# A change to a kernel

A Trainium2 kernel in raw Bass. Each change is traced through the code before it is run; then its result is given, and at the end why.

## The inputs

From the reference program:

~~~python
kernel_name = 'mk_rec_standalone_d1_rec_r8_f21417'
_drawn_inputs = setup_inputs
def setup_inputs(seed: int=0):
    np.random.seed(seed)
    _w = jnp.asarray
    def _rec_inputs():
        import jax
        import jax.numpy as jnp
        _rk = jax.random.key(seed)
        r_user_item_matrix = jax.random.uniform(jax.random.fold_in(_rk, 1), (2048, 750), jnp.float32, 0.0, 1)
        r_user_emb = -2.51807e-05 + 0.0199885 * jax.random.normal(jax.random.fold_in(_rk, 2), (2048, 64), jnp.float32)
        return (r_user_item_matrix, r_user_emb)
    r_user_item_matrix, r_user_emb = _rec_inputs()
    def _L0_rec_setup():
        import jax, jax.numpy as jnp
        import numpy as np
        U, I, F, H = (1000, 750, 128, 64)
        key = jax.random.key(seed)
        ks = jax.random.split(key, 7)
        return {'user_item_matrix': jax.random.uniform(ks[0], (U, I), dtype=jnp.float32), 'item_feature_matrix': jax.random.normal(ks[1], (I, F), dtype=jnp.float32), 'user_emb': jax.random.normal(ks[2], (U, H), dtype=jnp.float32) * 0.02, 'feat_w': jax.random.normal(ks[3], (F, H), dtype=jnp.float32) * (1.0 / np.sqrt(F)), 'feat_b': jax.random.normal(ks[4], (H,), dtype=jnp.float32) * 0.01, 'gcn_w': jax.random.normal(ks[5], (H, H), dtype=jnp.float32) * (1.0 / np.sqrt(H)), 'gcn_b': jax.random.normal(ks[6], (H,), dtype=jnp.float32) * 0.01}
    _L0_rec_all = _L0_rec_setup()
    _L0_rec_in = {k: v for k, v in _L0_rec_all.items() if k in ('item_feature_matrix', 'feat_w', 'feat_b', 'gcn_w', 'gcn_b')}
    del _L0_rec_all
    return {'r_user_item_matrix': r_user_item_matrix, 'r_user_emb': r_user_emb, 'L0_rec_item_feature_matrix': _L0_rec_in['item_feature_matrix'], 'L0_rec_feat_w': _L0_rec_in['feat_w'], 'L0_rec_feat_b': _L0_rec_in['feat_b'], 'L0_rec_gcn_w': _L0_rec_in['gcn_w'], 'L0_rec_gcn_b': _L0_rec_in['gcn_b']}
def setup_inputs(seed=0):
    import zlib
    import numpy as np
    out = dict(_drawn_inputs(seed))
    spreads = {}
    factors = {}
    for name, (base, spread) in spreads.items():
        noise = np.random.default_rng([zlib.crc32(name.encode()), seed]).standard_normal(out[name].shape)
        drawn = base * np.exp(spread * noise) if base else spread * noise
        out[name] = jnp.asarray(drawn.astype(out[name].dtype))
    for name, factor in factors.items():
        out[name] = (out[name] * factor).astype(out[name].dtype)
    return out
~~~

## The kernel

This version passes the check below.

~~~python
from contextlib import ExitStack
import concourse.bass as bass
from concourse import mybir
def lightgcn_scores(
    nc: bass.Bass,
    ratings: bass.AP,
    ratings_T: bass.AP,
    weights_emb_T: bass.AP,
    item_feat_T: bass.AP,
    small: bass.AP,
    scores: bass.AP,
):
    f32 = mybir.dt.float32
    ALU, ACT, AX = mybir.AluOpType, mybir.ActivationFunctionType, mybir.AxisListType
    P = 128
    USERS, ITEMS = ratings.shape
    H = 64
    TILES = USERS // P
    PAIRS = TILES // 2
    CH = 6
    IC = ITEMS // CH
    HALF = ITEMS // 2
    ONE = 32
    WIDE = ITEMS // 3
    EARLY, LATE = 4, TILES - 2
    LOADS = [(0, 1), (1, 1), (2, 1), (3, 1), (4, 2), (6, 2), (8, 2)] + [(t, 1) for t in range(10, TILES)]
    GROUPS = [(0,), (1,), (2, 3), (4, 5), (6,), (7,)]
    FLOOR = 1e-8
    R_dram = ratings.rearrange("(p t) i -> p t i", p=P)
    Y_dram = scores.rearrange("(p t) i -> p t i", p=P)
    Y_rows = scores.rearrange("(p t) i -> p (t i)", p=P)
    group_of = [next(g for g, pairs in enumerate(GROUPS) if j in pairs) for j in range(PAIRS)]
    def column_of(j):
        g = group_of[j]
        before = sum(len(GROUPS[k]) for k in range(g % 2, g, 2))
        return (before + GROUPS[g].index(j)) * P
    def load_of(t):
        return next(n for n, (first, k) in enumerate(LOADS) if first <= t < first + k)
    with ExitStack() as ctx:
        def sb(name, shape, dt=f32):
            return ctx.enter_context(nc.sbuf_tensor(name, shape, dt))
        def sem(name):
            return ctx.enter_context(nc.semaphore(name))
        R = sb("R", [P, TILES, ITEMS])
        RT = sb("RT", [P, PAIRS, CH, 2, P])
        Y = sb("Y", [P, TILES * ITEMS])
        S = sb("S", [P, small.shape[1]])
        ident, fwT, gb_row = S[:, 0:P], S[0:H, P:2 * P], S[:, 2 * P:2 * P + H]
        gb, fb = S[:, 2 * P + H:2 * P + H + 1], S[:, 2 * P + H + 1:2 * P + H + 2]
        WET = sb("WET", [P, P + PAIRS * P])
        WD, ET = WET[:, 0:P], WET[:, P:].rearrange("p (j n) -> p j n", j=PAIRS)
        FT = sb("FT", [P, ITEMS])
        zeros = sb("zeros", [P, 1], mybir.dt.bfloat16)
        ones = sb("ones", [P, ONE])
        FW = sb("FW", [P, H + 1])
        EW = sb("EW", [P, PAIRS, 2, H])
        XT = sb("XT", [P, HALF])
        half_neg = sb("half_neg", [P, TILES])
        rsum = sb("rsum", [P, TILES])
        rdeg = sb("rdeg", [P, TILES])
        du = sb("du", [P, TILES])
        sdeg = sb("sdeg", [P, TILES])
        duEW = sb("duEW", [P, TILES, H])
        bS = sb("bS", [P, TILES, H])
        Q = sb("Q", [P, TILES, H])
        csum = sb("csum", [3 * ONE, WIDE])
        cdeg = sb("cdeg", [IC, CH])
        di = sb("di", [IC, CH])
        Z = sb("Z", [IC, CH, H])
        V1 = sb("V1", [P, HALF])
        V2 = sb("V2", [P, HALF])
        V3 = sb("V3", [P, HALF])
        Vo = sb("Vo", [P, HALF])
        Vs = sb("Vs", [P, HALF])
        U = sb("U", [P, PAIRS, P])
        PB = [ctx.enter_context(nc.psum_tensor(f"PB{i}", [P, 512], f32)) for i in range(8)]
        B_U, B_G, B_X, B_CS, B_DI, B_CT, B_XT = (0, 1), 2, 3, 4, 5, 6, 7
        SLOTS = [(4, 5), (6, 7), (2, 3)]
        s_zeros, s_ones, s_half = sem("s_zeros"), sem("s_ones"), sem("s_half")
        s_small, s_feat = sem("s_small"), sem("s_feat")
        s_ET = [sem("s_ETa"), sem("s_ETb")]
        s_R = [sem(f"s_R{n}") for n in range(len(LOADS))]
        s_RT = [sem(f"s_RT{j}") for j in range(PAIRS)]
        s_fw_mm, s_fw, s_EW_mm, s_EW = (sem(f"s_{n}") for n in ("fw_mm", "fw", "EW_mm", "EW"))
        s_rsum, s_rdeg, s_du, s_duEW = (sem(f"s_{n}") for n in ("rsum", "rdeg", "du", "duEW"))
        s_sdeg, s_bS, s_Q, s_QP = (sem(f"s_{n}") for n in ("sdeg", "bS", "Q", "QP"))
        s_part, s_cs_mm, s_csum, s_ct, s_cdeg = (sem(f"s_{n}") for n in ("part", "cs_mm", "csum", "ct", "cdeg"))
        s_di, s_DI, s_Z = sem("s_di"), sem("s_DI"), sem("s_Z")
        s_X_mm, s_X, s_XT = sem("s_X_mm"), sem("s_X"), sem("s_XT")
        s_G, s_V1, s_V2, s_V3, s_Vo, s_Vs = (sem(f"s_{n}") for n in ("G", "V1", "V2", "V3", "Vo", "Vs"))
        s_U_mm, s_U = sem("s_U_mm"), sem("s_U")
        s_S = [sem("s_SA"), sem("s_SB")]
        s_Y = [sem("s_YA"), sem("s_YB")]
        s_stored = sem("s_stored")
        block = ctx.enter_context(nc.Block())
        def part(j):
            return Y[:, (8 + j) * ITEMS:(9 + j) * ITEMS]
        @block.sync
        def _(sp):
            half = P + PAIRS // 2 * P
            def load(n):
                t, k = LOADS[n]
                sp.dma_start(R[:, t:t + k, :], R_dram[:, t:t + k, :]).then_inc(s_R[n], 16)
            sp.dma_start(WET[:, 0:half], weights_emb_T[:, 0:half]).then_inc(s_ET[0], 16)
            load(0)
            load(1)
            sp.dma_start(WET[:, half:], weights_emb_T[:, half:]).then_inc(s_ET[1], 16)
            sp.dma_start(S[:, :], small).then_inc(s_small, 16)
            load(2)
            load(3)
            sp.dma_start(FT[:, :], item_feat_T).then_inc(s_feat, 16)
            for n in range(4, len(LOADS)):
                load(n)
            for j in range(PAIRS):
                sp.dma_start(RT[:, j, :, :, :], ratings_T[j]).then_inc(s_RT[j], 16)
            for j in range(PAIRS - 2):
                for s in range(2):
                    sp.wait_ge(s_Y[s], 2 * j + 2)
                sp.dma_start(Y_dram[:, 2 * j:2 * j + 2, :],
                             Y[:, 2 * j * ITEMS:(2 * j + 2) * ITEMS]).then_inc(s_stored, 16)
            for j in (PAIRS - 2, PAIRS - 1):
                first, middle = 2 * j * ITEMS, 2 * j * ITEMS + HALF
                for s in range(2):
                    sp.wait_ge(s_Y[s], 2 * j + 1)
                    at = first + 3 * HALF * s
                    sp.dma_start(Y_rows[:, at:at + HALF], Y[:, at:at + HALF]).then_inc(s_stored, 16)
                if j < PAIRS - 1:
                    for s in range(2):
                        sp.wait_ge(s_Y[s], 2 * j + 2)
                    sp.dma_start(Y_rows[:, middle:middle + ITEMS], Y[:, middle:middle + ITEMS]).then_inc(s_stored, 16)
            sp.wait_ge(s_Y[1], 2 * PAIRS)
            sp.dma_start(Y_rows[:, middle + HALF:middle + ITEMS],
                         Y[:, middle + HALF:middle + ITEMS]).then_inc(s_stored, 16)
            sp.wait_ge(s_stored, 16 * (PAIRS + 5))
        def scores_out(j, x, s):
            at = (2 * j + s) * ITEMS + (s ^ x) * HALF
            return Y[:, at:at + HALF]
        @block.scalar
        def _(act):
            for t in range(TILES):
                act.wait_ge(s_R[load_of(t)], 16)
                if t >= 8:
                    act.wait_ge(s_rsum, t - 7)
                nc.scalar.activation(Y[:, t % 8 * ITEMS:(t % 8 + 1) * ITEMS], R[:, t, :], ACT.Identity,
                                     accum_out=rsum[:, t:t + 1]).then_inc(s_rsum, 1)
            def propagated(g):
                first, k = GROUPS[g][0], len(GROUPS[g])
                at = column_of(first)
                act.wait_ge(s_U_mm, g + 1)
                nc.scalar.copy(U[:, first:first + k, :],
                               PB[B_U[g % 2]][:, at:at + k * P].rearrange("p (j u) -> p j u", u=P)).then_inc(s_U, 1)
            def evict(j, x):
                n = 2 * j + x
                act.wait_ge(s_S[0], n + 1)
                nc.scalar.activation(scores_out(j, x, 0), PB[SLOTS[n % 3][0]][:, 0:HALF], ACT.Copy,
                                     scale=du[:, 2 * j:2 * j + 1]).then_inc(s_Y[0], 1)
            act.wait_ge(s_du, PAIRS)
            act.wait_ge(s_rsum, TILES)
            propagated(0)
            act.wait_ge(s_V3, 1)
            nc.scalar.activation(Vo[:, :], V3[:, :], ACT.Identity, bias=gb).then_inc(s_Vo, 1)
            propagated(1)
            evict(0, 0)
            evict(0, 1)
            propagated(2)
            for j in (1, 2):
                evict(j, 0)
                evict(j, 1)
            propagated(3)
            for j in (3, 4):
                evict(j, 0)
                evict(j, 1)
            propagated(4)
            evict(5, 0)
            evict(5, 1)
            evict(6, 0)
            propagated(5)
            evict(6, 1)
            evict(7, 0)
            evict(7, 1)
            at = (TILES - 2) * ITEMS + HALF
            act.wait_ge(s_Y[0], 2 * PAIRS)
            nc.scalar.dma_start(Y_rows[:, at:at + HALF], Y[:, at:at + HALF]).then_inc(s_stored, 16)
        @block.gpsimd
        def _(pool):
            nc.gpsimd.memset(half_neg[:, :], -0.5).then_inc(s_half, 1)
            pool.wait_ge(s_half, 1)
            def inverse_roots(j):
                both = slice(2 * j, 2 * j + 2)
                pool.wait_ge(s_rsum, 2 * j + 2)
                nc.gpsimd.tensor_scalar(rdeg[:, both], rsum[:, both], 1.0, FLOOR, ALU.add, ALU.max).then_inc(s_rdeg, 1)
                pool.wait_ge(s_rdeg, j + 1)
                nc.gpsimd.tensor_tensor(du[:, both], rdeg[:, both], half_neg[:, 0:2], ALU.pow).then_inc(s_du, 1)
            def scaled(j):
                both = slice(2 * j, 2 * j + 2)
                pool.wait_ge(s_du, j + 1)
                pool.wait_ge(s_EW, j // 4 + 1)
                nc.gpsimd.tensor_tensor(duEW[:, both, :], EW[:, j, :, :], du[:, both].unsqueeze(2)
                                        .to_broadcast([P, 2, H]), ALU.mult).then_inc(s_duEW, 1)
            def degrees_scaled(n):
                tiles = slice(8 * n, 8 * n + 8)
                pool.wait_ge(s_du, 4 * n + 4)
                nc.gpsimd.tensor_tensor(sdeg[:, tiles], rdeg[:, tiles], du[:, tiles], ALU.mult).then_inc(s_sdeg, 1)
            def biased(tiles):
                nc.gpsimd.tensor_tensor(bS[:, tiles, :], gb_row.unsqueeze(1).to_broadcast([P, 8, H]),
                                        sdeg[:, tiles].unsqueeze(2).to_broadcast([P, 8, H]),
                                        ALU.mult).then_inc(s_bS, 1)
                pool.wait_ge(s_bS, 1)
                nc.gpsimd.tensor_tensor(Q[:, tiles, :], bS[:, tiles, :], duEW[:, tiles, :],
                                        ALU.add).then_inc(s_QP, 1)
            for j in range(4):
                inverse_roots(j)
                scaled(j)
            degrees_scaled(0)
            for j in range(4, PAIRS - 1):
                inverse_roots(j)
                scaled(j)
            inverse_roots(PAIRS - 1)
            pool.wait_ge(s_cdeg, 1)
            nc.gpsimd.tensor_tensor(di[:, :], cdeg[:, :], half_neg[0:IC, 0:CH], ALU.pow).then_inc(s_di, 1)
            scaled(PAIRS - 1)
            degrees_scaled(1)
            pool.wait_ge(s_small, 16)
            pool.wait_ge(s_sdeg, 2)
            pool.wait_ge(s_duEW, PAIRS)
            biased(slice(8, 16))
        @block.vector
        def _(dve):
            nc.vector.memset(zeros[:, :], 0.0).then_inc(s_zeros, 1)
            nc.vector.memset(ones[:, :], 1.0).then_inc(s_ones, 1)
            for k in range(2):
                dve.wait_ge(s_EW_mm, k + 1)
                nc.vector.tensor_copy(EW[:, 4 * k:4 * k + 4, :, :],
                                      PB[B_U[k]][:, :].rearrange("p (j s h) -> p j s h", s=2, h=H)).then_inc(s_EW, 1)
            dve.wait_ge(s_fw_mm, 1)
            nc.vector.tensor_copy(FW[:, :], PB[B_X][:, 0:H + 1]).then_inc(s_fw, 1)
            dve.wait_ge(s_X_mm, 1)
            dve.wait_ge(s_fw, 1)
            nc.vector.tensor_scalar(XT[:, :], PB[B_X][:, 0:HALF], FW[:, H:H + 1], None, ALU.add).then_inc(s_X, 1)
            for j in range(EARLY // 2, LATE // 2):
                for t in (2 * j, 2 * j + 1):
                    dve.wait_ge(s_R[load_of(t)], 16)
                nc.vector.reduce_sum(part(j - EARLY // 2), R[:, 2 * j:2 * j + 2, :].rearrange("p t i -> p i t"),
                                     AX.X).then_inc(s_part, 1)
            dve.wait_ge(s_small, 16)
            dve.wait_ge(s_sdeg, 1)
            dve.wait_ge(s_duEW, 4)
            for t in range(8):
                nc.vector.scalar_tensor_tensor(out=Q[:, t, :], in0=gb_row, scalar=sdeg[:, t:t + 1],
                                               in1=duEW[:, t, :], op0=ALU.mult, op1=ALU.add).then_inc(s_Q, 1)
            dve.wait_ge(s_cs_mm, 1)
            nc.vector.tensor_scalar(csum[:, :], PB[B_CS][0:3 * ONE, 0:WIDE], 1.0, FLOOR,
                                    ALU.add, ALU.max).then_inc(s_csum, 1)
            dve.wait_ge(s_ct, 1)
            nc.vector.tensor_copy(cdeg[:, :].rearrange("p (a k) -> p a k", k=2),
                                  PB[B_CT][0:IC, 0:2 * P].rearrange("p (k a r) -> p a k r", k=2, r=ONE)[:, 0:3, :, 0]
                                  ).then_inc(s_cdeg, 1)
            dve.wait_ge(s_di, 1)
            dve.wait_ge(s_XT, 1)
            nc.vector.tensor_tensor(Z[:, :, :].rearrange("p (b c) h -> p c b h", b=2),
                                    PB[B_XT][0:IC, 0:CH * H].rearrange("p (c b h) -> p c b h", b=2, h=H),
                                    di[:, :].rearrange("p (b c) -> p c b", b=2).unsqueeze(3)
                                    .to_broadcast([IC, CH // 2, 2, H]), ALU.mult).then_inc(s_Z, 1)
            dve.wait_ge(s_DI, 1)
            dve.wait_ge(s_X, 1)
            nc.vector.tensor_tensor(V1[:, :], PB[B_DI][:, 0:HALF], XT[:, :], ALU.mult).then_inc(s_V1, 1)
            dve.wait_ge(s_V1, 1)
            dve.wait_ge(s_G, 1)
            nc.vector.tensor_tensor(V2[:, :], PB[B_G][:, 0:HALF], V1[:, :], ALU.add).then_inc(s_V2, 1)
            dve.wait_ge(s_V2, 1)
            nc.vector.tensor_tensor(V3[:, :], PB[B_DI][:, 0:HALF], V2[:, :], ALU.mult).then_inc(s_V3, 1)
            dve.wait_ge(s_V3, 1)
            dve.wait_ge(s_small, 16)
            for s in range(2):
                own, other = slice(H * s, H * s + H), slice(H - H * s, 2 * H - H * s)
                nc.vector.tensor_scalar(Vs[other, :], V3[own, :], gb[own, :], None, ALU.add).then_inc(s_Vs, 1)
            dve.wait_ge(s_du, PAIRS)
            for j in range(PAIRS):
                for x in range(2):
                    n = 2 * j + x
                    dve.wait_ge(s_S[1], n + 1)
                    nc.vector.tensor_scalar(scores_out(j, x, 1), PB[SLOTS[n % 3][1]][:, 0:HALF],
                                            du[:, 2 * j + 1:2 * j + 2], None, ALU.mult).then_inc(s_Y[1], 1)
        @block.tensor
        def _(pe):
            def warm(columns):
                nc.tensor.matmul(PB[B_XT][:, 0:columns], zeros[:, :].to_broadcast([P, P]),
                                 zeros[:, :].to_broadcast([P, columns]), start=True, stop=True)
            def embed(k):
                pe.wait_ge(s_ET[0], 16)
                pe.wait_ge(s_ET[k], 16)
                for n in range(4):
                    last = nc.tensor.matmul(PB[B_U[k]][:, P * n:P * n + P], ET[:, 4 * k + n, :], WD,
                                            start=True, stop=True, skip_group_check=True)
                last.then_inc(s_EW_mm, 1)
            def feature_weights():
                pe.wait_ge(s_small, 16)
                nc.tensor.matmul(PB[B_X][:, 0:H], fwT, WD[0:H, 0:H], start=True, stop=True, skip_group_check=True)
                for b in range(2):
                    rows = slice(H * b, H * b + H)
                    last = nc.tensor.matmul(PB[B_X][rows, H:H + 1], WD[rows, rows], fb[rows, :],
                                            start=True, stop=True, skip_group_check=True)
                last.then_inc(s_fw_mm, 1)
            def aggregate(j, halves=(0, 1)):
                pe.wait_ge(s_duEW, j + 1)
                for t in (2 * j + s for s in halves):
                    pe.wait_ge(s_R[load_of(t)], 16)
                    for b in range(2):
                        last = nc.tensor.matmul(PB[B_G][H * b:H * b + H, 0:HALF], duEW[:, t, :],
                                                R[:, t, b * HALF:(b + 1) * HALF],
                                                start=(t == 0), stop=(t == TILES - 1))
                if j == PAIRS - 1:
                    last.then_inc(s_G, 1)
            def column_sums(source, first=False, final=False):
                for a in range(3):
                    last = nc.tensor.matmul(PB[B_CS][ONE * a:ONE * a + ONE, 0:WIDE], ones[:, :],
                                            source[:, WIDE * a:WIDE * a + WIDE], start=first, stop=final)
                if final:
                    last.then_inc(s_cs_mm, 1)
            def column_sums_of_part(n):
                pe.wait_ge(s_part, n + 1)
                column_sums(part(n))
            def column_sums_of_tile(t):
                pe.wait_ge(s_R[load_of(t)], 16)
                column_sums(R[:, t, :], first=(t == 0), final=(t == TILES - 1))
            def column_sums_by_item():
                pe.wait_ge(s_csum, 1)
                for k in range(2):
                    last = nc.tensor.transpose(PB[B_CT][0:IC, P * k:P * k + 3 * ONE], csum[:, IC * k:IC * k + IC],
                                               ident[0:3 * ONE, 0:3 * ONE])
                last.then_inc(s_ct, 1)
            def features():
                pe.wait_ge(s_feat, 16)
                pe.wait_ge(s_fw, 1)
                for b in range(2):
                    last = nc.tensor.matmul(PB[B_X][H * b:H * b + H, 0:HALF], FW[:, 0:H],
                                            FT[:, b * HALF:(b + 1) * HALF], start=True, stop=True)
                last.then_inc(s_X_mm, 1)
            def features_by_item():
                pe.wait_ge(s_X, 1)
                for c in range(CH // 2):
                    last = nc.tensor.transpose(PB[B_XT][0:IC, c * P:(c + 1) * P], XT[:, c * IC:(c + 1) * IC], ident)
                last.then_inc(s_XT, 1)
            def item_scales():
                pe.wait_ge(s_di, 1)
                for c in range(CH // 2):
                    for b in range(2):
                        k = CH // 2 * b + c
                        last = nc.tensor.matmul(PB[B_DI][H * b:H * b + H, c * IC:(c + 1) * IC],
                                                di[:, k:k + 1].to_broadcast([IC, H]), ident[0:IC, 0:IC],
                                                start=True, stop=True, skip_group_check=True)
                last.then_inc(s_DI, 1)
            def users_own(j):
                pe.wait_ge(s_EW, 2)
                if j < 4:
                    pe.wait_ge(s_Q, 2 * j + 2)
                else:
                    pe.wait_ge(s_QP, 1)
                nc.tensor.matmul(PB[B_U[group_of[j] % 2]][:, column_of(j):column_of(j) + P],
                                 Q[:, 2 * j:2 * j + 2, :].rearrange("p s h -> p (s h)"), ident,
                                 start=(j < 2), stop=False, is_transpose=True, skip_group_check=True)
            def propagate(g):
                pairs = GROUPS[g]
                first, k = pairs[0], len(pairs)
                bank, at = PB[B_U[g % 2]], column_of(first)
                if g >= 2:
                    pe.wait_ge(s_U, g - 1)
                for j in pairs:
                    if j >= 4:
                        users_own(j)
                    pe.wait_ge(s_RT[j], 16)
                for c in range(CH):
                    for s in range(2):
                        last = nc.tensor.matmul(bank[H * s:H * s + H, at:at + k * P], Z[:, c, :],
                                                RT[0:IC, first:first + k, c, s, :],
                                                start=False, stop=(c == CH - 1), skip_group_check=True)
                last.then_inc(s_U_mm, 1)
            def score(j, units=(0, 1)):
                pe.wait_ge(s_U, group_of[j] + 1)
                for x in units:
                    n = 2 * j + x
                    if n == 0:
                        pe.wait_ge(s_Vo, 1)
                    if n == 1:
                        pe.wait_ge(s_Vs, 2)
                    for s in range(2):
                        if n >= 3:
                            pe.wait_ge(s_Y[s], n - 2)
                        rows = slice(H * s, H * s + H)
                        nc.tensor.matmul(PB[SLOTS[n % 3][s]][:, 0:HALF], U[rows, j, :],
                                         (Vs if x else Vo)[rows, :], start=True, stop=True).then_inc(s_S[s], 1)
            pe.wait_ge(s_zeros, 1)
            for _ in range(8):
                warm(4 * P)
            embed(0)
            pe.wait_ge(s_ones, 1)
            column_sums_of_tile(0)
            column_sums_of_tile(1)
            embed(1)
            feature_weights()
            column_sums_of_tile(2)
            aggregate(0)
            column_sums_of_tile(3)
            features()
            aggregate(1)
            features_by_item()
            for j in range(2, 5):
                column_sums_of_part(j - 2)
                aggregate(j)
            column_sums_of_part(3)
            aggregate(5, (0,))
            column_sums_of_tile(TILES - 2)
            column_sums_of_part(4)
            column_sums_of_tile(TILES - 1)
            aggregate(5, (1,))
            column_sums_by_item()
            aggregate(6)
            for j in range(4):
                users_own(j)
            item_scales()
            aggregate(PAIRS - 1)
            pe.wait_ge(s_Z, 1)
            propagate(0)
            propagate(1)
            score(0)
            propagate(2)
            score(1)
            score(2)
            propagate(3)
            score(3)
            score(4)
            propagate(4)
            score(5)
            score(6, (0,))
            propagate(5)
            score(6, (1,))
            score(7)
def kernel(r_user_item_matrix, r_user_emb, L0_rec_item_feature_matrix, L0_rec_feat_w, L0_rec_feat_b,
           L0_rec_gcn_w, L0_rec_gcn_b):
    import numpy as np
    import concourse.bacc as bacc
    from concourse.bass_utils import run_bass_kernel_spmd
    ratings, emb, feats, feat_w, feat_b, gcn_w, gcn_b = (
        np.asarray(a) for a in (r_user_item_matrix, r_user_emb, L0_rec_item_feature_matrix, L0_rec_feat_w,
                                L0_rec_feat_b, L0_rec_gcn_w, L0_rec_gcn_b))
    users, items = ratings.shape
    hidden = emb.shape[1]
    by_tile = ratings.reshape(128, 8, 2, 6, items // 6)
    ratings_T = np.zeros((8, 128, 6, 2, 128), dtype=ratings.dtype)
    ratings_T[:, 0:items // 6] = by_tile.transpose(1, 4, 3, 2, 0)
    emb_T = emb.reshape(128, 8, 2, hidden).transpose(2, 3, 1, 0).reshape(2 * hidden, users // 2)
    weights = np.zeros((2 * hidden, 2 * hidden), dtype=ratings.dtype)
    weights[0:hidden, 0:hidden] = weights[hidden:, hidden:] = gcn_w
    weights_emb_T = np.concatenate([weights, emb_T], axis=1)
    small = np.zeros((128, 2 * 128 + hidden + 2), dtype=ratings.dtype)
    small[:, 0:128] = np.eye(128)
    small[0:hidden, 128:256] = feat_w.T
    small[:, 256:256 + hidden] = np.tile(gcn_b, (128, 1))
    small[:, 256 + hidden] = np.tile(gcn_b, 2)
    small[:, 257 + hidden] = np.tile(feat_b, 2)
    arrays = {"ratings": ratings, "ratings_T": ratings_T, "weights_emb_T": weights_emb_T, "item_feat_T": feats.T, "small": small}
    arrays = {name: np.ascontiguousarray(a) for name, a in arrays.items()}
    nc = bacc.Bacc("TRN2", target_bir_lowering=False, num_devices=1)
    args = [nc.dram_tensor(name, a.shape, mybir.dt.from_np(a.dtype), kind="ExternalInput").ap()
            for name, a in arrays.items()]
    out = nc.dram_tensor("scores", (users, items), mybir.dt.float32, kind="ExternalOutput").ap()
    lightgcn_scores(nc, *args, out)
    result = run_bass_kernel_spmd(nc, [arrays], core_ids=[0])
    return result.results[0]["scores"]
~~~

## The check

Each version is built for the chip and then run in the instruction-level simulator with its race detector on. The run must end, and the outputs must be finite and agree with the reference within bounds. A version can fail by a data race, a semaphore race, a deadlock, NaN or inf, wrong values, a read of memory that it has not written, or a refusal by the build. The simulator fills memory that was never written with NaN and refuses most reads of bytes that still belong to an earlier tile.

## Change 1, to the kernel above

~~~diff
--- before.py
+++ after.py
@@ -8,6 +8,7 @@
     weights_emb_T: bass.AP,
     item_feat_T: bass.AP,
     small: bass.AP,
+    item_places: bass.AP,
     scores: bass.AP,
 ):
     f32 = mybir.dt.float32
@@ -21,9 +22,9 @@
     IC = ITEMS // CH
     HALF = ITEMS // 2
     ONE = 32
-    WIDE = ITEMS // 3
+    STRIPES, STEP = P // ONE, IC // 4
     EARLY, LATE = 4, TILES - 2
-    LOADS = [(0, 1), (1, 1), (2, 1), (3, 1), (4, 2), (6, 2), (8, 2)] + [(t, 1) for t in range(10, TILES)]
+    LOADS = [(t, 1) for t in range(TILES)]
     GROUPS = [(0,), (1,), (2, 3), (4, 5), (6,), (7,)]
     FLOOR = 1e-8
     R_dram = ratings.rearrange("(p t) i -> p t i", p=P)
@@ -63,10 +64,11 @@
         duEW = sb("duEW", [P, TILES, H])
         bS = sb("bS", [P, TILES, H])
         Q = sb("Q", [P, TILES, H])
-        csum = sb("csum", [3 * ONE, WIDE])
-        cdeg = sb("cdeg", [IC, CH])
-        di = sb("di", [IC, CH])
-        Z = sb("Z", [IC, CH, H])
+        spread = sb("spread", [P, IC])
+        csum = sb("csum", [P, CH, ONE])
+        cdeg = sb("cdeg", [P, CH])
+        di = sb("di", [P, CH])
+        Z = sb("Z", [P, CH, H])
         V1 = sb("V1", [P, HALF])
         V2 = sb("V2", [P, HALF])
         V3 = sb("V3", [P, HALF])
@@ -74,7 +76,7 @@
         Vs = sb("Vs", [P, HALF])
         U = sb("U", [P, PAIRS, P])
         PB = [ctx.enter_context(nc.psum_tensor(f"PB{i}", [P, 512], f32)) for i in range(8)]
-        B_U, B_G, B_X, B_CS, B_DI, B_CT, B_XT = (0, 1), 2, 3, 4, 5, 6, 7
+        B_U, B_G, B_X, B_CS, B_DI, B_XT = (0, 1), 2, 3, 4, 5, 7
         SLOTS = [(4, 5), (6, 7), (2, 3)]
         s_zeros, s_ones, s_half = sem("s_zeros"), sem("s_ones"), sem("s_half")
         s_small, s_feat = sem("s_small"), sem("s_feat")
@@ -84,7 +86,8 @@
         s_fw_mm, s_fw, s_EW_mm, s_EW = (sem(f"s_{n}") for n in ("fw_mm", "fw", "EW_mm", "EW"))
         s_rsum, s_rdeg, s_du, s_duEW = (sem(f"s_{n}") for n in ("rsum", "rdeg", "du", "duEW"))
         s_sdeg, s_bS, s_Q, s_QP = (sem(f"s_{n}") for n in ("sdeg", "bS", "Q", "QP"))
-        s_part, s_cs_mm, s_csum, s_ct, s_cdeg = (sem(f"s_{n}") for n in ("part", "cs_mm", "csum", "ct", "cdeg"))
+        s_part, s_cs_mm, s_csum, s_cdeg = (sem(f"s_{n}") for n in ("part", "cs_mm", "csum", "cdeg"))
+        s_spread, s_duEW_last = sem("s_spread"), sem("s_duEW_last")
         s_di, s_DI, s_Z = sem("s_di"), sem("s_DI"), sem("s_Z")
         s_X_mm, s_X, s_XT = sem("s_X_mm"), sem("s_X"), sem("s_XT")
         s_G, s_V1, s_V2, s_V3, s_Vo, s_Vs = (sem(f"s_{n}") for n in ("G", "V1", "V2", "V3", "Vo", "Vs"))
@@ -111,6 +114,7 @@
             sp.dma_start(FT[:, :], item_feat_T).then_inc(s_feat, 16)
             for n in range(4, len(LOADS)):
                 load(n)
+            sp.dma_start(spread[:, :], item_places).then_inc(s_spread, 16)
             for j in range(PAIRS):
                 sp.dma_start(RT[:, j, :, :, :], ratings_T[j]).then_inc(s_RT[j], 16)
             for j in range(PAIRS - 2):
@@ -217,12 +221,12 @@
                 scaled(j)
             inverse_roots(PAIRS - 1)
             pool.wait_ge(s_cdeg, 1)
-            nc.gpsimd.tensor_tensor(di[:, :], cdeg[:, :], half_neg[0:IC, 0:CH], ALU.pow).then_inc(s_di, 1)
-            scaled(PAIRS - 1)
+            nc.gpsimd.tensor_tensor(di[:, :], cdeg[:, :], half_neg[:, 0:CH], ALU.pow).then_inc(s_di, 1)
             degrees_scaled(1)
             pool.wait_ge(s_small, 16)
             pool.wait_ge(s_sdeg, 2)
-            pool.wait_ge(s_duEW, PAIRS)
+            pool.wait_ge(s_duEW, PAIRS - 1)
+            pool.wait_ge(s_duEW_last, 1)
             biased(slice(8, 16))
         @block.vector
         def _(dve):
@@ -245,22 +249,27 @@
             dve.wait_ge(s_small, 16)
             dve.wait_ge(s_sdeg, 1)
             dve.wait_ge(s_duEW, 4)
-            for t in range(8):
-                nc.vector.scalar_tensor_tensor(out=Q[:, t, :], in0=gb_row, scalar=sdeg[:, t:t + 1],
-                                               in1=duEW[:, t, :], op0=ALU.mult, op1=ALU.add).then_inc(s_Q, 1)
+            def own(tiles):
+                for t in tiles:
+                    nc.vector.scalar_tensor_tensor(out=Q[:, t, :], in0=gb_row, scalar=sdeg[:, t:t + 1],
+                                                   in1=duEW[:, t, :], op0=ALU.mult, op1=ALU.add).then_inc(s_Q, 1)
+            own(range(0, 4))
             dve.wait_ge(s_cs_mm, 1)
-            nc.vector.tensor_scalar(csum[:, :], PB[B_CS][0:3 * ONE, 0:WIDE], 1.0, FLOOR,
-                                    ALU.add, ALU.max).then_inc(s_csum, 1)
-            dve.wait_ge(s_ct, 1)
-            nc.vector.tensor_copy(cdeg[:, :].rearrange("p (a k) -> p a k", k=2),
-                                  PB[B_CT][0:IC, 0:2 * P].rearrange("p (k a r) -> p a k r", k=2, r=ONE)[:, 0:3, :, 0]
-                                  ).then_inc(s_cdeg, 1)
+            nc.vector.transpose(csum[:, :, :].rearrange("p k q -> p (k q)"),
+                                PB[B_CS][:, 0:CH * ONE]).then_inc(s_csum, 1)
+            dve.wait_ge(s_csum, 1)
+            nc.vector.tensor_scalar(cdeg[:, :], csum[:, :, 0], 1.0, FLOOR, ALU.add, ALU.max).then_inc(s_cdeg, 1)
+            last = slice(TILES - 2, TILES)
+            dve.wait_ge(s_du, PAIRS)
+            nc.vector.tensor_tensor(duEW[:, last, :], EW[:, PAIRS - 1, :, :], du[:, last].unsqueeze(2)
+                                    .to_broadcast([P, 2, H]), ALU.mult).then_inc(s_duEW_last, 1)
             dve.wait_ge(s_di, 1)
             dve.wait_ge(s_XT, 1)
             nc.vector.tensor_tensor(Z[:, :, :].rearrange("p (b c) h -> p c b h", b=2),
-                                    PB[B_XT][0:IC, 0:CH * H].rearrange("p (c b h) -> p c b h", b=2, h=H),
+                                    PB[B_XT][:, 0:CH * H].rearrange("p (c b h) -> p c b h", b=2, h=H),
                                     di[:, :].rearrange("p (b c) -> p c b", b=2).unsqueeze(3)
-                                    .to_broadcast([IC, CH // 2, 2, H]), ALU.mult).then_inc(s_Z, 1)
+                                    .to_broadcast([P, CH // 2, 2, H]), ALU.mult).then_inc(s_Z, 1)
+            own(range(4, 8))
             dve.wait_ge(s_DI, 1)
             dve.wait_ge(s_X, 1)
             nc.vector.tensor_tensor(V1[:, :], PB[B_DI][:, 0:HALF], XT[:, :], ALU.mult).then_inc(s_V1, 1)
@@ -301,9 +310,11 @@
                     last = nc.tensor.matmul(PB[B_X][rows, H:H + 1], WD[rows, rows], fb[rows, :],
                                             start=True, stop=True, skip_group_check=True)
                 last.then_inc(s_fw_mm, 1)
-            def aggregate(j, halves=(0, 1)):
-                pe.wait_ge(s_duEW, j + 1)
-                for t in (2 * j + s for s in halves):
+            def aggregate(j):
+                pe.wait_ge(s_duEW, min(j + 1, PAIRS - 1))
+                if j == PAIRS - 1:
+                    pe.wait_ge(s_duEW_last, 1)
+                for t in (2 * j, 2 * j + 1):
                     pe.wait_ge(s_R[load_of(t)], 16)
                     for b in range(2):
                         last = nc.tensor.matmul(PB[B_G][H * b:H * b + H, 0:HALF], duEW[:, t, :],
@@ -312,9 +323,10 @@
                 if j == PAIRS - 1:
                     last.then_inc(s_G, 1)
             def column_sums(source, first=False, final=False):
-                for a in range(3):
-                    last = nc.tensor.matmul(PB[B_CS][ONE * a:ONE * a + ONE, 0:WIDE], ones[:, :],
-                                            source[:, WIDE * a:WIDE * a + WIDE], start=first, stop=final)
+                chunks = source.rearrange("p (k i) -> p k i", k=CH)
+                for a in range(STRIPES):
+                    last = nc.tensor.matmul(PB[B_CS][ONE * a:ONE * a + ONE, 0:CH * ONE], ones[:, :],
+                                            chunks[:, :, STEP * a:STEP * a + ONE], start=first, stop=final)
                 if final:
                     last.then_inc(s_cs_mm, 1)
             def column_sums_of_part(n):
@@ -323,12 +335,6 @@
             def column_sums_of_tile(t):
                 pe.wait_ge(s_R[load_of(t)], 16)
                 column_sums(R[:, t, :], first=(t == 0), final=(t == TILES - 1))
-            def column_sums_by_item():
-                pe.wait_ge(s_csum, 1)
-                for k in range(2):
-                    last = nc.tensor.transpose(PB[B_CT][0:IC, P * k:P * k + 3 * ONE], csum[:, IC * k:IC * k + IC],
-                                               ident[0:3 * ONE, 0:3 * ONE])
-                last.then_inc(s_ct, 1)
             def features():
                 pe.wait_ge(s_feat, 16)
                 pe.wait_ge(s_fw, 1)
@@ -339,15 +345,18 @@
             def features_by_item():
                 pe.wait_ge(s_X, 1)
                 for c in range(CH // 2):
-                    last = nc.tensor.transpose(PB[B_XT][0:IC, c * P:(c + 1) * P], XT[:, c * IC:(c + 1) * IC], ident)
+                    chunk = XT[:, c * IC:(c + 1) * IC]
+                    stripes = bass.AP(chunk.tensor, chunk.offset, [list(chunk.ap[0]), [STEP, STRIPES], [1, ONE]])
+                    last = nc.tensor.transpose(PB[B_XT][:, c * P:(c + 1) * P], stripes, ident)
                 last.then_inc(s_XT, 1)
             def item_scales():
                 pe.wait_ge(s_di, 1)
+                pe.wait_ge(s_spread, 16)
                 for c in range(CH // 2):
                     for b in range(2):
                         k = CH // 2 * b + c
                         last = nc.tensor.matmul(PB[B_DI][H * b:H * b + H, c * IC:(c + 1) * IC],
-                                                di[:, k:k + 1].to_broadcast([IC, H]), ident[0:IC, 0:IC],
+                                                di[:, k:k + 1].to_broadcast([P, H]), spread[:, :],
                                                 start=True, stop=True, skip_group_check=True)
                 last.then_inc(s_DI, 1)
             def users_own(j):
@@ -366,13 +375,13 @@
                 if g >= 2:
                     pe.wait_ge(s_U, g - 1)
                 for j in pairs:
-                    if j >= 4:
+                    if j >= 2:
                         users_own(j)
                     pe.wait_ge(s_RT[j], 16)
                 for c in range(CH):
                     for s in range(2):
                         last = nc.tensor.matmul(bank[H * s:H * s + H, at:at + k * P], Z[:, c, :],
-                                                RT[0:IC, first:first + k, c, s, :],
+                                                RT[:, first:first + k, c, s, :],
                                                 start=False, stop=(c == CH - 1), skip_group_check=True)
                 last.then_inc(s_U_mm, 1)
             def score(j, units=(0, 1)):
@@ -404,21 +413,17 @@
             features()
             aggregate(1)
             features_by_item()
-            for j in range(2, 5):
+            for j in range(2, 6):
                 column_sums_of_part(j - 2)
                 aggregate(j)
-            column_sums_of_part(3)
-            aggregate(5, (0,))
             column_sums_of_tile(TILES - 2)
             column_sums_of_part(4)
             column_sums_of_tile(TILES - 1)
-            aggregate(5, (1,))
-            column_sums_by_item()
             aggregate(6)
-            for j in range(4):
+            for j in range(2):
                 users_own(j)
+            aggregate(PAIRS - 1)
             item_scales()
-            aggregate(PAIRS - 1)
             pe.wait_ge(s_Z, 1)
             propagate(0)
             propagate(1)
@@ -447,7 +452,12 @@
     hidden = emb.shape[1]
     by_tile = ratings.reshape(128, 8, 2, 6, items // 6)
     ratings_T = np.zeros((8, 128, 6, 2, 128), dtype=ratings.dtype)
-    ratings_T[:, 0:items // 6] = by_tile.transpose(1, 4, 3, 2, 0)
+    item_places = np.zeros((128, items // 6), dtype=ratings.dtype)
+    item_of = np.arange(items // 6)
+    stripe = np.minimum(item_of // 31, 3)
+    place = 32 * stripe + item_of - 31 * stripe
+    ratings_T[:, place] = by_tile.transpose(1, 4, 3, 2, 0)
+    item_places[place, item_of] = 1
     emb_T = emb.reshape(128, 8, 2, hidden).transpose(2, 3, 1, 0).reshape(2 * hidden, users // 2)
     weights = np.zeros((2 * hidden, 2 * hidden), dtype=ratings.dtype)
     weights[0:hidden, 0:hidden] = weights[hidden:, hidden:] = gcn_w
@@ -458,7 +468,8 @@
     small[:, 256:256 + hidden] = np.tile(gcn_b, (128, 1))
     small[:, 256 + hidden] = np.tile(gcn_b, 2)
     small[:, 257 + hidden] = np.tile(feat_b, 2)
-    arrays = {"ratings": ratings, "ratings_T": ratings_T, "weights_emb_T": weights_emb_T, "item_feat_T": feats.T, "small": small}
+    arrays = {"ratings": ratings, "ratings_T": ratings_T, "weights_emb_T": weights_emb_T, "item_feat_T": feats.T, "small": small,
+              "item_places": item_places}
     arrays = {name: np.ascontiguousarray(a) for name, a in arrays.items()}
     nc = bacc.Bacc("TRN2", target_bir_lowering=False, num_devices=1)
     args = [nc.dram_tensor(name, a.shape, mybir.dt.from_np(a.dtype), kind="ExternalInput").ap()
~~~

### Trace

1. Hunks in order.
   - New argument `item_places`.
   - `STRIPES, STEP = P // ONE, IC // 4` = 4, 31. `LOADS` becomes 16 single tiles.
   - `spread` [128,125] is added. `csum` becomes [128,6,32]. `cdeg`, `di` and `Z` grow to 128 partitions.
   - `B_CT` (bank 6) and `s_ct` go. `s_spread` and `s_duEW_last` come.
   - Sync queue: one more load, of `spread`.
   - Pool: `scaled(PAIRS - 1)` is removed and the waits become 7 plus `s_duEW_last`.
   - Vector: `own` is split in two, a block transpose of bank 4 is added, `cdeg` comes from `csum`, `duEW[:, 14:16]` is made here, and `Z` spans 128 rows.
   - Tensor: four-stripe column sums, a striped transpose to bank 7, `item_scales` over `spread`, later `users_own(2)` and `users_own(3)`, a new order.
   - Host: `place`, `ratings_T`, `item_places`.

2. Do the stripes cover every item? They start at 0, 31, 62, 93 and are 32 long: 0..31, 31..62, 62..93, 93..124. The last index, 124, is inside the 125-wide chunk. On the host, item 0 goes to place 0, item 30 to 30, item 31 to 32, item 62 to 64, item 93 to 96 and item 124 to 127. Places 31, 63 and 95 hold duplicates, and their rows of `ratings_T` and `item_places` stay zero. `ratings_T[:, place]` has shape (8,125,6,2,128), as has the transposed right side. All rows are defined.

3. Arguments: the dictionary ends with `small`, `item_places`, then `out`. The signature ends with `small, item_places, scores`. They agree.

4. Column sums. `chunks[:, :, STEP * a:STEP * a + ONE]` is [128,6,32], 192 columns, into `PB[B_CS][32a:32a+32, 0:192]`. That is below 512 columns. A flat output against a two-level moving operand also occurs in `propagate` with k = 2. Is an output at partition 96 legal for a = 3? The Trainium skill (TensorE) gives output starts 0/32/64/96 for column tiles, and M = 32 fits the last one. `start` on tile 0 clears bank 4 in one quadrant per stripe, so no stripe clears another's bits. Tiles 0..3, parts 0..4 (tiles 4..13), 14 and 15 each enter once. Tile 15 is issued last with `final` and raises `s_cs_mm`. The counts hold.

5. `nc.vector.transpose` reads [128,192] fp32 of bank 4, fully written, after `s_cs_mm`. The skill describes the DVE transpose as independent 32×32 blocks. Block (a,k) gives csum[32a+q, k, r] = PB4[32a+r, 32k+q], the sum for item 31a+q of chunk k, equal for every r. Reading `csum[:, :, 0]` therefore gives the right value at place 32a+q. Both sizes divide by 32. Is a PSUM source legal? One skill table names SBUF → SBUF for this path, while the PSUM page lets VectorE read any dtype. The output is fp32 in SBUF. The access page supports it; a small doubt about the builder remains.

6. `cdeg` reads `csum` behind `dve.wait_ge(s_csum, 1)`, so the same-engine dependency is fenced. The +1 and the floor moved here. `di` on Pool waits for `s_cdeg`, and `half_neg[:, 0:CH]` is [128,6]. Duplicate rows hold real sums, so `di` is finite everywhere.

7. `features_by_item` builds `[list(chunk.ap[0]), [STEP, STRIPES], [1, ONE]]`: partitions from dim 0, then 4 × 32 = 128 stationary columns, maximum 3·31+31 = 124. The partition step stays one row, which the SBUF page requires. Overlapping reads do no harm. Output [128,128] at columns 0, 128, 256 of bank 7 fills the 384 columns that `Z` reads. Row 32a+q holds item 31a+q, with columns b·64+h, matching the `p c b h` view and `di` as `(b c)`. The open point is whether the transpose helper accepts a three-dimensional input. 4·32 matches the 128 output rows, and no printed line refuses it.

8. `item_scales`: `di[:, k:k+1]` broadcast [128,64] against `spread` [128,125]. Each column of `spread` has a single 1, so the product is di at that item's place. Zero times a finite duplicate adds nothing. `spread` is loaded whole and `pe.wait_ge(s_spread, 16)` precedes the read. Columns end at 375.

9. `propagate` contracts 128 rows of `Z` and `RT`. The `RT` load covers all 128 partitions and its padding is zero, so duplicates contribute nothing. `s_RT[j]` guards it.

10. `duEW[:, 14:16]` on Vector waits `s_du` ≥ 8 but has no wait on `s_EW`. Is its read of `EW` ordered after Vector's own copy? Pool's `scaled(4)` waits for `s_EW` ≥ 2 before Pool reaches `inverse_roots(7)`, which makes `s_du` 8. So `s_du` ≥ 8 implies the second copy completed. Ordered through Pool.
   Readers: `aggregate(7)` and `biased` both wait on `s_duEW_last`. `s_duEW` now ends at 7, after `scaled(6)`. The waits are min(j+1, 7), 7 and 4, all reachable.

11. Is there a cycle? Tensor reaches tile 15's sums needing `s_part` 5 and `s_duEW` 6. Pool gives 7 before waiting on `s_cdeg`. Vector then makes `csum`, `cdeg` and `duEW_last`, needing only `s_rsum` 16 through Pool. Tensor's `aggregate(6)` needs 7. `users_own(0)` and `users_own(1)` need `s_Q` 2 and 4, and `own(range(0, 4))` gives 4 earlier. `aggregate(7)` follows, then `item_scales` on `s_di`. Vector makes `Z`, then Q 4..7, before waiting on `s_DI`. `propagate(2)` needs `s_Q` 6 and 8, already independent of it. No cycle.
   The later `own, other = slice(...)` rebinds the name only after both calls.

12. Late `users_own(2)` and `users_own(3)` write bank 0, columns 128..383, with `start` false. `users_own(0)` cleared the whole bank in all four quadrants, and `propagate(0)` set columns 0..127 only. The first fp32 write at 128..383 overwrites, then products accumulate. Could this meet Scalar's read of bank 0? `pe.wait_ge(s_U, g - 1)` with g = 2 waits for U's first copy before any of these writes. Pairs 4..7 follow the same line in banks 0 and 1.

13. Reuse of banks: score n = 0 writes banks 4 and 5 after `s_Vo`, which follows V3, itself past the transpose and the DI reads. n = 1 writes 6 and 7 after `s_Vs` 2, past `Z`. While Vector reads bank 4, Tensor works in 2, 0 and 1; during the read of 7 it is in 2 or 5. The two U banks were released by `s_EW` ≥ 2.

14. Per-tile `LOADS` keep `load_of(t)` = t, each semaphore receiving one 16. SBUF growth is a few hundred bytes per partition, far from the limit.

15. Every data path lands on the right item and every new read has a writer and a wait. The riskiest ordering is the read of `EW` in step 10, closed by `pool.wait_ge(s_EW, j // 4 + 1)` before the last `s_du`. The residual risk is a refusal by the builder of the striped stationary operand, the PSUM-sourced block transpose or the output at partition 96. No printed line or skill rule forbids them, so a pass is expected.

Verdict before the run: it passes the check (chance of passing: 84 in 100).

### Result

The version was refused by the build.

~~~text
AssertionError: matmul: the stationary operand (lhsT) lowers to [[375, 128], [31, 4], [1, 32]], which must be a [K, M] pattern with exactly one free dimension (got 3 dims including the partition dim); slice or rearrange lhsT so its free dims merge (the compiler back end: "RHS AP can only have one free dimension")
  line 478, in kernel: lightgcn_scores(nc, *args, out)
  line 293, in lightgcn_scores: @block.tensor
  line 415, in _: features_by_item()
  line 350, in features_by_item: last = nc.tensor.transpose(PB[B_XT][:, c * P:(c + 1) * P], stripes, ident)
~~~

## Trying a fix

The message refuses `stripes`, the stationary operand of the transpose in `features_by_item`. Its pattern is [375, 128] for the partitions of `XT`, then [31, 4] and [1, 32]. The two free dims cannot merge, since four runs of 32 would need a step of 32 and `STEP` is 31. Step 7 left this open. The change set it off by replacing the contiguous slice with the overlapping `bass.AP`. A repair needs stationary operands with one free dim that still fill rows 32a to 32a+31 of `PB[B_XT]`. Four 32-column transposes per chunk do this without another copy of `XT`. In `column_sums` the multi-level `chunks` operand is moving, as in `propagate`, and `ones` is flat; `Z[:, c, :]`, the `Q` view and the `di` broadcast each keep one free dim.

~~~diff
--- before.py
+++ after.py
@@ -346,7 +346,8 @@
                 pe.wait_ge(s_X, 1)
                 for c in range(CH // 2):
-                    chunk = XT[:, c * IC:(c + 1) * IC]
-                    stripes = bass.AP(chunk.tensor, chunk.offset, [list(chunk.ap[0]), [STEP, STRIPES], [1, ONE]])
-                    last = nc.tensor.transpose(PB[B_XT][:, c * P:(c + 1) * P], stripes, ident)
+                    for a in range(STRIPES):
+                        at = c * IC + STEP * a
+                        last = nc.tensor.transpose(PB[B_XT][ONE * a:ONE * a + ONE, c * P:(c + 1) * P],
+                                                   XT[:, at:at + ONE], ident)
                 last.then_inc(s_XT, 1)
             def item_scales():
~~~

Each stationary operand is now 32 adjacent columns of `XT`, ending at most at 2·125 + 93 + 32 = 375. Twelve transposes fill all 128 rows and 384 columns that `Z` reads; the last raises `s_XT` once. Nothing accumulates in this bank, so cleared bits do no harm. Remaining risks are a transpose written at partition 96, and the PSUM source of `nc.vector.transpose`, which the build may not have judged. Both look acceptable, so a pass is likely. Chance of passing: 82 in 100.

The patched version was refused by the build.

~~~text
DOES NOT COMPILE: (Matmult: I-436)Source Kernel "kernel:"File "kernel.py",line 350 [INTERNAL_ERROR] [NCC_IBIR151] PSUM partition on transpose matrix multiplication outputs must be 0, got partition 32 instead!
[cut]
~~~

### A second try, on top of the first

The first fault is gone: its cause was right, and the stationary slice is no longer refused. The patch fell short, because its outputs break another rule. The message, cut after its stack frames, says a transpose matmul must write from PSUM partition 0 and got 32: the stripe a = 1 at `ONE * a`. Stripes 2 and 3 would start at 64 and 96. The other printed tensor-engine transpose, in `users_own`, already starts at partition 0. A repair can place the four stripes without the transpose mode. A plain matmul of `XT[:, at:at + ONE]` against `ident` computes the same 32 by 128 block, and `column_sums` uses plain matmuls at these output partitions. The bank holds several groups side by side, as in `item_scales`, so the same start, stop and `skip_group_check` arguments serve.

~~~diff
--- before.py
+++ after.py
@@ -348,6 +348,7 @@
                     for a in range(STRIPES):
                         at = c * IC + STEP * a
-                        last = nc.tensor.transpose(PB[B_XT][ONE * a:ONE * a + ONE, c * P:(c + 1) * P],
-                                                   XT[:, at:at + ONE], ident)
+                        last = nc.tensor.matmul(PB[B_XT][ONE * a:ONE * a + ONE, c * P:(c + 1) * P],
+                                                XT[:, at:at + ONE], ident,
+                                                start=True, stop=True, skip_group_check=True)
                 last.then_inc(s_XT, 1)
             def item_scales():
~~~

The partition rule names transposes, and these are now ordinary matmuls with K = 128, M = 32, N = 128. Each sum holds one `XT` value times 1 and 127 finite values times 0, so values stay within bounds. Twelve matmuls overwrite every row and column that `Z` reads, and the last raises `s_XT`. `feature_weights` has already waited for `ident`. The chief remaining risk is the vector block transpose out of PSUM, possibly hidden by this refusal. Chance of passing: 84 in 100.

The patched version passed the check.

The run confirms that one free dim per stationary operand, with plain matmuls for the stripes, satisfies the build and the check; the patched version was not run on a chip. The block transpose out of PSUM and the outputs at partition 96 passed as well. The patch cures the fault for the check and keeps the striped layout. It gives up the transpose mode in `features_by_item` and issues twelve matmuls where three transposes stood.

## Why change 1 failed

The deciding rule comes from the first message: the stationary operand of a matmul or transpose must be a [K, M] pattern with exactly one free dimension. Neighbouring stripes share one item, so no view of `XT` in plain item order can merge them. Before the change, each transpose took `XT[:, c * IC:(c + 1) * IC]`, 125 contiguous columns.

The second rule comes from the second message: in float32, as here, a transpose on the tensor engine must write from PSUM partition 0. The old output, `PB[B_XT][0:IC, c * P:(c + 1) * P]`, kept it, and so did the change itself; only the first try broke it. A plain matmul against `ident` is not bound by that rule.

On a chip. The build refuses this version, so no program exists and nothing reaches a chip.

The trace in hindsight. Step 7 went wrong. It named the open point, whether the helper accepts a three-dimensional input, then closed it with "no printed line refuses it". It checked the partition step and the bounds but not whether the free dimensions merge. The passing code pointed the way: its stationary operands have one free dimension or are merged first, as in `Q[:, 2 * j:2 * j + 2, :].rearrange("p s h -> p (s h)")`, while multi-level patterns such as `RT[0:IC, first:first + k, c, s, :]` appear as the moving operand. Step 4 compared moving operands, which says nothing of this one; its rule on output starts holds for plain matmuls but did not carry over to the transposes of the first try. Step 15 listed the striped stationary operand as a residual risk but forecast a pass. Its two other doubts, the block transpose from PSUM and the output at partition 96, are lines that the patched version keeps. Step 13 places Tensor in bank 2 or 5 during the read of bank 7, but no wait orders that read after `users_own(0)` and `users_own(1)`, so Tensor may also be in bank 0 or 1; none of these is bank 7, and the slip did not decide the result.

To carry over. When a change gives a matmul or transpose a hand-built or strided stationary operand, check that its free dimensions merge into one, outer step equal to inner count times inner step; overlapping stripes (31 against 32) cannot. When the operand is split instead, check where each output starts: in float32, as here, a tensor-engine transpose must write from PSUM partition 0, while a plain float32 matmul against the identity may write a stripe at 32, 64 or 96.
